# A change to a kernel

A Trainium2 kernel in raw Bass. Each change is traced through the code before it is run; then its result is given, and at the end why.

## The inputs

From the reference program:

~~~python
kernel_name = 'mk_hybrid_d1_jaxref_r8_079c1e'
~~~

The reference program's inputs, by name, type and shape:

~~~text
L0_attn_a_x: float32 [16, 512, 128]
L0_attn_a_norm_w: float32 [128]
L0_attn_a_in_proj_w: float32 [512, 128]
L0_attn_a_conv_w: float32 [256, 4]
L0_attn_a_conv_b: float32 [256]
L0_attn_a_x_proj_w: float32 [40, 256]
L0_attn_a_dt_w: float32 [256, 8]
L0_attn_a_dt_b: float32 [256]
L0_attn_a_A_log: float32 [256, 16]
L0_attn_a_Dp: float32 [256]
L0_attn_a_out_proj_w: float32 [128, 256]
L0_attn_a_ff_w1: float32 [128, 128]
L0_attn_a_ff_b1: float32 [128]
L0_attn_a_ff_w2: float32 [128, 128]
L0_attn_a_ff_b2: float32 [128]
L0_attn_a_ff_ln_w: float32 [128]
L0_attn_a_ff_ln_b: float32 [128]
L0_attn_b_W_in: float32 [128, 128]
L0_attn_b_b_in: float32 [128]
L0_attn_b_B_mat: float32 [128, 16]
L0_attn_b_C_mat: float32 [16, 128]
L0_attn_b_W_B: float32 [128, 128]
L0_attn_b_b_B: float32 [128]
L0_attn_b_W_D: float32 [128, 128]
L0_attn_b_b_D: float32 [128]
L0_attn_b_W_out: float32 [128, 128]
L0_attn_b_b_out: float32 [128]
L0_attn_b_W_ig: float32 [128, 16]
L0_attn_b_b_ig: float32 [16]
L0_attn_b_W_fg: float32 [128, 16]
L0_attn_b_b_fg: float32 [16]
L0_attn_b_gamma: float32 [128]
L0_attn_b_beta: float32 [128]
L0_ffn_w_q: float32 [128, 1024]
L0_ffn_keys: float32 [8, 32, 2, 64]
L0_ffn_w_down: float32 [8192, 128]
L0_ffn_w_up: float32 [8192, 128]
~~~

## The kernel

This version passes the check below. Parts that the changes do not touch are left out, as marked.

~~~python
from contextlib import ExitStack
import concourse.bass as bass
from concourse import mybir
ALU = mybir.AluOpType
ACT = mybir.ActivationFunctionType
F32 = mybir.dt.float32
BF16 = mybir.dt.bfloat16
I32 = mybir.dt.int32
U32 = mybir.dt.uint32
AX_X = mybir.AxisListType.X
P = 128
NB, T = 16, 512
NT = T // P
DI = 256
NH = DI // P
NS = 16
# ... lines 17 to 26 left out
BC = 2 * NS
# ... lines 28 to 32 left out
NCR = 1
# ... lines 34 to 37 left out
PRE, CORE, POST = "pre", "core", "post"
OFFSET = {PRE: 1, CORE: 0, POST: -1}
DEPTH = 4
LAST_ITERATION = NB - 1 + DEPTH
LOOP_FROM, LOOP_TO = 5, 15
LATE = NB - 1
TURN = 4 * NS
# ... lines 45 to 47 left out
SLOTS = {
    "pe_turn_x": (PRE, (8,)),
    "pe_conv": (PRE, (9, 17, 22, 26)),
    "pe_xproj": (PRE, (34,)),
    "pe_rest": (PRE, (36, 39)),
    "pe_dt": (PRE, (41, 43)),
    "pe_skip": (CORE, (58,)),
# ... lines 55 to 74 left out
    "act_rstd_x": (PRE, (2,)),
    "act_rms_x": (PRE, (3,)),
    "act_keep_x": (PRE, (18,)),
    "act_norm_x": (PRE, (4,)),
    "act_turn_x": (PRE, (6,)),
    "act_conv": (PRE, (14, 20, 22, 29)),
    "act_silu": (PRE, (29, 62)),
    "act_dbl": (PRE, (35,)),
    "act_soft": (PRE, (40, 42)),
    "act_split": (PRE, (36, 38)),
    "act_exp": (PRE, (50,)),
    "act_ln": (PRE, (50,)),
# ... lines 87 to 110 left out
    "dve_stats_x": (PRE, (0,)),
    "dve_square_x": (PRE, (2,)),
    "dve_shift_x": (PRE, (4,)),
# ... lines 114 to 120 left out
    "dve_stats_b": (POST, (100,)),
    "dve_shift_b": (POST, (112,)),
    "dve_scan_b": (POST, (126,)),
    "dve_x3": (POST, (151,)),
    "dve_stats_e2": (POST, (159,)),
    "dve_shift_e2": (POST, (172,)),
    "dve_top_e2": (POST, (177, 178, 182, 184)),
    "dve_index_e2": (POST, (181, 193)),
    "dve_dot_e2": (POST, (212, 220, 234, 236)),
    "dve_weigh_e2": (POST, (229, 244)),
    "pool_delta": (PRE, (49,)),
    "pool_x3": (POST, (115,)),
# ... lines 133 to 139 stand in the diff
    "pe_ff1": (POST, (0,)),
    "pe_ff2": (POST, (10,)),
    "pe_ln_a": (POST, (14,)),
    "pe_turn_e1": (POST, (26,)),
    "pe_sim_e1": (POST, (27, 29, 40, 40)),
    "pe_flip_e1": (POST, (31, 46)),
    "pe_code_e1": (POST, (31, 48)),
    "pe_sum_e1": (POST, (80, 88)),
    "pe_turn_b": (POST, (110,)),
    "pe_xp": (POST, (110,)),
    "pe_gate": (POST, (121,)),
    "pe_y": (POST, (125,)),
# ... lines 152 to 203 left out
POOL_STATES = (1, 3, 5, 7, 9, 11, 13)
DVE_STATES = tuple(n for n in range(NS) if n not in POOL_STATES)
SUM_AT = [min(n + 1 + (n in POOL_STATES), NS - 1) for n in range(NS)]
SUM_ORDER = sorted(range(NS), key=lambda n: (SUM_AT[n], n))
def summed(n):
    return SUM_ORDER.index(n)
def offset(phase, slot):
    return OFFSET[phase] - slot // TURN
def due(stage, i, q, slot):
    phase, slots = SLOTS[stage]
    last = isinstance(i, int) and i >= LATE and stage in LAST_SLOTS
    for k, own in enumerate(slots):
        new = LAST_SLOTS[stage][1][k] if last else own
        both = last and i == LATE and new // TURN < own // TURN
        for x in (own, new) if both else (new,):
            o = offset(phase, x)
            assert -DEPTH <= o <= OFFSET[phase] and new // TURN <= own // TURN
            if x % TURN == slot and (not isinstance(i, int) or 0 <= i + o < NB):
                yield i + o, (q + o) % 2, k
def at(b, per, k=0):
    return b * per + (k + 1)
def later(b):
    return not (isinstance(b, int) and b == 0)
def in_tail(site, m):
    return isinstance(m, int) and m >= (NB - 1 if site == 1 else TAIL_E2)
def at_end(site, m, half):
    return site == 2 and isinstance(m, int) and m == NB - 1 and half == 1
def second(b):
    return not (isinstance(b, int) and b < 2)
def phases(i):
    return {p for p, o in OFFSET.items() if p != POST and 0 <= i + o < NB}
def run_pipeline(eng, iteration):
# ... lines 236 to 238 left out
    every = {PRE, CORE}
# ... lines 240 to 244 left out
def build(nc, A):
    with ExitStack() as ctx:
        def sb(name, shape, dt=F32):
            return ctx.enter_context(nc.sbuf_tensor(name, shape, dt))
        def sem(name):
            return ctx.enter_context(nc.semaphore(name))
        ident = sb("ident", [P, P])
        pick = sb("pick", [P, BC], BF16)
# ... lines 253 to 292 left out
        xrT = sb("xrT", [P, NK - 1 + T])
        ucs = [sb(f"ucs{q}", [P, 2 * NH, T]) for q in range(2)]
        split = [sb(f"split{q}", [P, T], BF16) for q in range(2)]
        delta = [sb(f"delta{q}", [P, NH, T]) for q in range(2)]
        du = [sb(f"du{q}", [P, NH, T]) for q in range(2)]
        st0, mv0 = sb("st0", [P, NT, 6]), sb("mv0", [P, NT, 2])
        ln0, rs0, m20, rr0, s20 = (sb(n, [P, NT]) for n in ("ln0", "rs0", "m20", "rr0", "s20"))
        dA = sb("dA", [P, NDA, NH, T])
        hp = sb("hp", [P, NP, NH, T])
        c_row = sb("c_row", [P, NCR, T])
        outT, h1T, x_res = (sb(n, [P, T]) for n in ("outT", "h1T", "x_res"))
# ... lines 304 to 310 left out
        xnbT = sb("xnbT", [P, T])
        xpT, gates = (sb(n, [P, T]) for n in ("xpT", "gates"))
        off0, offx, offB = (sb(n, [P, NT]) for n in ("off0", "offx", "offB"))
        class Experts:
            def __init__(self, n, copies):
# ... lines 316 to 318 left out
                self.xnT = sb(f"xnT{n}", [P, T])
# ... lines 320 to 326 left out
                self.index = sb(f"index{n}", [P, NT, HEADS], U32)
# ... lines 328 to 361 left out
        b_ps = ctx.enter_context(nc.psum_tensor("b_ps", [P, 1, T], F32))
        c_ps = ctx.enter_context(nc.psum_tensor("c_ps", [P, 1, T], F32))
        fed_ps = ctx.enter_context(nc.psum_tensor("fed_ps", [P, NH, T], F32))
        ysum = ctx.enter_context(nc.psum_tensor("ysum", [P, NH, T], F32))
        bank = [ctx.enter_context(nc.psum_tensor(f"bank{k}", [P, T], F32)) for k in range(2)]
# ... lines 367 to 372 left out
        first_gates = sem("first_gates")
# ... lines 374 to 397 left out
        rest_mm = sem("rest_mm")
        part2 = sem("part2")
        split_done = sem("split_done")
        dt_mm = sem("dt_mm")
        dt_sb = sem("dt_sb")
        dt_exp = sem("dt_exp")
        dt_log = sem("dt_log")
        delta_done = sem("delta_done")
        du_done = sem("du_done")
        decays = sem("decays")
        b_spread = sem("b_spread")
        c_spread = sem("c_spread")
# ... lines 410 to 416 stand in the diff
        xres_loaded = sem("xres_loaded")
        a_out = sem("a_out")
        a_out_sb = sem("a_out_sb")
        a_h1 = sem("a_h1")
        a_h1_sb = sem("a_h1_sb")
        a_z = sem("a_z")
        a_stats = sem("a_stats")
        a_logged = sem("a_logged")
        a_rstd = sem("a_rstd")
        a_scaled = sem("a_scaled")
        x1_done = sem("x1_done")
        b_stats = sem("b_stats")
# ... lines 429 to 463 left out
        all_x = e2.rows[:].rearrange("p t h d -> p (t h d)").rearrange("p (b a d) -> p b a d", b=NB, a=NT)
        def everywhere(row):
            return row.partition_broadcast(P)
        first_loads = [
            (in_t, A["in_proj_t"]), (taps.rearrange("p k d -> p (k d)"), everywhere(A["taps"])),
            (norm_w[:], A["norm_w"]), (conv_b[:], A["conv_b"]), (dt_b[:], A["dt_b"]), (decay[:], A["A_log"]),
        ]
        first_padded = [
            (w_xproj[:, :, DT0:DT0 + DR], A["xproj_t"][:, :, 0:DR]), (w_dt[DT0:DT0 + DR, :], A["dt_w_t"]),
        ] + [(w_xproj[:, :, r:r + BC], A["xproj_t"][:, :, DR:DR + BC]) for r in PART]
        loads = [
            (wq_t, A["wq_t"]), (key_t, A["key_t"]), (wb_t, A["wb_t"]), (d_skip[:], A["Dp"]),
            (ln_w, everywhere(A["ln_w"])), (ln_b[:], everywhere(A["ln_b"])),
            (gamma, everywhere(A["gamma"])), (beta[:], everywhere(A["beta"])),
            (w_out[:], A["out_t"]), (w_ff1[:], A["ff1_t"]),
            (w_ff2[:], A["ff2_t"]), (w_xp[:], A["W_in"]),
            (w_d[:], A["W_D"]), (w_y[:], A["W_out"]), (b_ff1[:], A["b1"]),
            (b_ff2[:], A["b2"]), (b_xp[:], A["b_in"]), (b_y[:], A["b_out"]), (b_d[:], A["b_D"]),
            (b_wb[:], A["b_B"]), (b_mat[:], A["B_mat"]),
            (w_gate[:, IG:IG + NS], A["W_ig"]), (w_gate[:, FG:FG + NS], A["W_fg"]),
            (w_c[IG:IG + NS, :], A["C_mat"]), (b_gate[IG:IG + NS, :], A["b_ig"]),
            (b_gate[FG:FG + NS, :], A["b_fg"]),
# ... lines 486 to 488 left out
        with nc.Block() as setup:
            @setup.sync
            def _(sp):
                sp.dma_start(x_in[:], A["x"][0]).then_inc(x_loaded, 16)
                for dst, src in first_loads[1::2]:
                    sp.dma_start(dst, src).then_inc(first_in, 16)
                sp.wait_ge(cleared, 1)
                for dst, src in first_padded[1::2]:
                    sp.dma_start(dst, src).then_inc(first_in, 16)
# ... lines 498 to 518 left out
            def _(dve):
# ... lines 520 to 522 left out
                for tile in (xrT, split[0], split[1], gates):
# ... lines 524 to 530 left out
                dve.wait_ge(cleared, 1)
                nc.vector.tensor_tensor(pick[:], ident[:, 0:BC], ident[:, PART[1]:PART[1] + BC],
                                        ALU.add).then_inc(cleared, 1)
                dve.wait_ge(cleared, 2)
                nc.vector.tensor_tensor(pick[:], pick[:], ident[:, PART[2]:PART[2] + BC], ALU.add)
            @setup.scalar
            def _(act):
                for dst, src in first_loads[0::2]:
                    act.dma_start(dst, src).then_inc(first_in, 16)
                act.wait_ge(cleared, 1)
                for dst, src in first_padded[0::2]:
                    act.dma_start(dst, src).then_inc(first_in, 16)
        def multiplied(c, n):
# ... lines 544 to 556 stand in the diff
                        sp.dma_start(dst, src).then_inc(weights_in, 16)
                b = {p: i + o for p, o in OFFSET.items()}
                if PRE in has:
                    n = b[PRE]
                    if later(n):
                        sp.wait_ge(p_normed, at(n - 1, 1))
                        sp.wait_ge(p_kept, at(n - 1, 1))
# ... lines 564 to 575 stand in the diff
                        else:
                            sp.wait_ge(all_kept, 16 * NB)
                        sp.dma_start(x_res[:].rearrange("p (a d) -> p a d", a=NT),
                                     A["x_shifted"][m]).then_inc(xres_loaded, 16)
                    for m, r, _ in due("sp_store", i, q, slot):
                        if at_end(2, m, 1):
                            sp.wait_ge(e2.added, at(m, 2, 0))
                            sp.dma_start(A["y"][m][:, 0:HALF, :], x3[r][:, 0:HALF, :]).then_inc(stored, 16)
                            for t in range(HALF, NT):
                                sp.wait_ge(e2.end_tile, t - HALF + 1)
                                sp.dma_start(A["y"][m][:, t:t + 1, :], x3[r][:, t:t + 1, :]).then_inc(stored, 16)
                            continue
                        sp.wait_ge(e2.added, at(m, 2, 1))
                        sp.dma_start(A["y"][m], x3[r][:]).then_inc(stored, 16)
            run_pipeline(sp, iteration)
            sp.wait_ge(stored, 16 * (NB + HALF))
        @block.tensor
        def _(pe):
# ... lines 594 to 598 left out
            def fill(k, i, m, stage, step, s, per, nth=0):
                phase, slots = SLOTS[stage]
                busy[k] = (s, per, nth, m - i if isinstance(i, int) else offset(phase, slots[step]))
# ... lines 602 to 654 left out
            def fold_keys(groups):
                pe.wait_ge(weights_in, 16 * LOADS)
                for g in groups:
                    nc.tensor.matmul(ysum[:, 1, g * KEYS:(g + 1) * KEYS], wq_t[:, g, :], key_t[:, g, :],
# ... lines 659 to 670 left out
            def first_batch():
                pe.wait_ge(p_normed, 1)
                for t in range(NT):
                    mm = nc.tensor.transpose(ysum[:, 1, t * P:(t + 1) * P], xr[:, t, :], ident[:])
# ... lines 675 to 677 left out
                for k in range(NH):
                    for tap in range(NK):
                        mm = nc.tensor.matmul(bank[k][:], w_taps[:, tap, k * P:(k + 1) * P], xrT[:, tap:tap + T],
                                              start=(tap == 0), stop=(tap == NK - 1))
                    mm.then_inc(conv_mm, 1)
                for k in range(NH):
                    nc.tensor.matmul(fed_ps[:, k, :], w_res[:, k * P:(k + 1) * P], xrT[:, NK - 1:NK - 1 + T],
                                     start=True, stop=True).then_inc(conv_mm, 1)
                pe.wait_ge(silu_done, 1)
                for j in range(NH):
                    mm = nc.tensor.matmul(ysum[:, 0, :], w_xproj[:, j, :], ucs[0][:, j, :], start=(j == 0),
                                          stop=(j == NH - 1))
                mm.then_inc(dbl_mm, 1)
                pe.wait_ge(first_gates, 1)
                nc.tensor.matmul(bank[0][:], w_dt[BX:, 0:P], gates[BX:, :], start=True, stop=True).then_inc(dt_mm, 1)
                pe.wait_ge(dbl_sb, 1)
                nc.tensor.matmul(ysum[:, 0, :], minus[:], split[0][:], start=False, stop=True,
# ... lines 695 to 697 left out
                nc.tensor.matmul(ysum[:, 0, :], minus[:], split[0][:], start=False, stop=True,
# ... lines 699 to 702 left out
                nc.tensor.matmul(b_ps[:, 0, :], pick[:, 0:1].to_broadcast([P, P]), split[0][:], start=True,
# ... lines 704 to 706 left out
            def iteration(i, q, has):
# ... lines 708 to 710 left out
                if isinstance(i, int) and i == -1:
                    first_batch()
                    return
                if isinstance(i, int) and i == 1:
                    pe.wait_ge(cleared, 8)
                b = {p: i + o for p, o in OFFSET.items()}
                def spread_b(c, part, n):
                    if n:
                        pe.wait_ge(fed, at(c, NS, n - 1))
                    else:
                        pe.wait_ge(split_done, at(c, 1))
                        if later(c):
                            pe.wait_ge(fed, at(c - 1, NS, NS - 1))
# ... lines 724 to 740 stand in the diff
                            pe.wait_ge(y_gated, at(c - 1, 1))
                        if isinstance(i, int) and i == 0 and n == 1:
                            pe.wait_ge(cleared, 7)
                        for k in [x for x in SUM_ORDER if SUM_AT[x] == n]:
                            pe.wait_ge(*multiplied(c, k))
                            for j in range(NH):
                                mm = nc.tensor.matmul(ysum[:, j, :], ident[:], hp[:, BUFFER[k], j, :],
                                                      start=(k == SUM_ORDER[0]), stop=(k == SUM_ORDER[-1]))
                            mm.then_inc(y_sum, 1)
                    for m, r, _ in due("pe_skip", i, q, slot):
                        pe.wait_ge(silu_done, at(m, 2, 0))
                        for j in range(NH):
                            nc.tensor.matmul(ysum[:, j, :], w_skip[:, j, :], ucs[r][:, j, :], start=False, stop=False)
# ... lines 754 to 764 left out
                    for m, r, k in due("pe_conv", i, q, slot):
# ... lines 766 to 769 left out
                        if k < NH:
                            for tap in range(NK):
                                mm = nc.tensor.matmul(bank[0][:], w_taps[:, tap, k * P:(k + 1) * P],
                                                      xrT[:, tap:tap + T], start=(tap == 0), stop=(tap == NK - 1))
                        else:
                            mm = nc.tensor.matmul(bank[0][:], w_res[:, (k - NH) * P:(k - NH + 1) * P],
                                                  xrT[:, NK - 1:NK - 1 + T], start=True, stop=True)
# ... lines 777 to 786 left out
                    for m, r, k in due("pe_rest", i, q, slot):
                        claim(0, i)
                        nc.tensor.matmul(bank[0][:], minus[:], split[r][:], start=False, stop=True,
# ... lines 790 to 798 left out
                    if isinstance(i, int) and i == 0 and slot == BIAS_SLOT:
# ... lines 800 to 805 left out
                    if PRE in has and slot == TURN - 4:
                        spread_b(b[PRE], split[1 - q], 0)
# ... lines 808 to 880 left out
        def _(act):
# ... lines 882 to 897 left out
            def squared(k, out, total, s, m):
                if later(m):
# ... lines 900 to 909 left out
            def experts_norm(e, rows, r, m):
                act.wait_ge(e.shifted, at(m, 1))
                if e.copies == 1 and later(m):
                    act.wait_ge(e.turned, at(m - 1, 1))
                    act.wait_ge(e.dotted, at(m - 1, NT, NT - 1))
                elif e.copies == 2 and second(m):
                    act.wait_ge(e.dotted, at(m - 2, NT, NT - 1))
                normalise(e.xn[r], rows, e.rs, e.off, e.normed)
            def experts_turned(e, k, m):
                act.wait_ge(e.turned, at(m, 1))
                nc.scalar.activation(e.xnT[:], bank[k][:], ACT.Copy).then_inc(e.turned_sb, 1)
            def experts_flip(e, k, m, half):
# ... lines 922 to 924 left out
                elif later(m):
                    act.wait_ge(e.coded, at(m - 1, 2, 1))
                nc.scalar.activation(e.flip[:].rearrange("p t g -> p (t g)"), bank[k][:].bitcast(BF16),
                                     ACT.Copy).then_inc(e.flipped_sb, 1)
# ... lines 929 to 940 left out
            def experts_out(e, k, dst, m, half):
# ... lines 942 to 945 left out
                nc.scalar.activation(dst[:, tiles, :], tokens(k)[:, tiles, :], ACT.Copy).then_inc(e.added, 1)
            def experts_scale(e, m, t):
                if in_tail(e.site, m):
                    return
                if t % HALF == 0 or isinstance(m, int):
                    act.wait_ge(e.weighed, at(m, 2, t // HALF))
                for h in range(HEADS):
                    row = e.rows[:, t, h, P:2 * P]
                    op = nc.scalar.activation(row, row, ACT.Copy, scale=e.coef[:, t, h:h + 1])
                op.then_inc(e.scaled, 1)
            def first_batch():
# ... lines 957 to 962 left out
                normalise(xr, x_in, s20, offx, p_normed)
                needs(SILU)
                act.wait_ge(p_turned, 1)
                nc.scalar.activation(xrT[:, NK - 1:NK - 1 + T], ysum[:, 1, :], ACT.Copy).then_inc(p_turned_sb, 1)
                normalise(xn0[0], x_in, rs0, off0, p_kept)
                for k in range(NH):
                    act.wait_ge(conv_mm, k + 1)
                    nc.scalar.activation(ucs[0][:, k, :], bank[k][:], ACT.Identity,
                                         bias=conv_b[:, k:k + 1]).then_inc(conv_sb, 2)
                act.wait_ge(conv_sb, 2 * NH)
                nc.scalar.activation(ucs[0][:, 0:NH, :], ucs[0][:, 0:NH, :], ACT.Silu).then_inc(silu_done, 1)
                act.wait_ge(conv_mm, 2 * NH)
# ... lines 975 to 983 stand in the diff
                    act.wait_ge(first_soft, 3 * j + 1)
                    nc.scalar.activation(du[0][:, j, :], du[0][:, j, :], ACT.Exp, scale=-1.0).then_inc(first_soft, 1)
                    act.wait_ge(first_soft, 3 * j + 2)
                    nc.scalar.activation(du[0][:, j, :], du[0][:, j, :], ACT.Ln, bias=1.0).then_inc(first_soft, 1)
                act.wait_ge(first_soft, 3 * NH)
                act.sem_inc(dt_exp, 1)
                act.sem_inc(dt_log, 1)
                act.wait_ge(first_in, 16 * FIRST)
                nc.scalar.activation(decay[:], decay[:], ACT.Exp).then_inc(decay_made, 1)
                act.wait_ge(decay_made, 1)
                nc.scalar.mul(decay[:], decay[:], -1.0).then_inc(decay_made, 1)
            def iteration(i, q, has):
                if isinstance(i, int) and i == -1:
                    first_batch()
                    return
                if isinstance(i, int) and i == 1:
                    act.wait_ge(cleared, 8)
                b = {p: i + o for p, o in OFFSET.items()}
                def decays_of(n):
                    c = b[CORE]
                    needs(EXP_AND_LN)
                    if n == 0:
                        act.wait_ge(decay_made, 2)
                        act.wait_ge(delta_done, at(c, 1))
                    if n >= NDA:
                        act.wait_ge(scanned, at(c, NS, n - NDA))
                    elif later(c):
                        act.wait_ge(scanned, at(c - 1, NS, NS + n - NDA))
                    for j in range(NH):
                        op = nc.scalar.activation(dA[:, n % NDA, j, 1:T], delta[q][:, j, 1:T], ACT.Exp,
                                                  scale=decay[:, j, n:n + 1])
                    op.then_inc(decays, 1)
                for slot in range(TURN):
                    n, part = divmod(slot, TURN // NS)
# ... lines 1018 to 1032 stand in the diff
                        inverse_root(mv0[:, :, 1], ln0, rs0, p_logged, at(m, 2, 0), p_rstd)
                    for m, r, _ in due("act_rms_x", i, q, slot):
                        needs(EXP_AND_LN)
                        act.wait_ge(p_square, at(m, 2, 1))
                        inverse_root(m20[:], ln0, rr0, p_logged, at(m, 2, 1), p_rstd)
                    for m, r, _ in due("act_out", i, q, slot):
                        act.wait_ge(a_out, at(m, 1))
                        if later(m):
                            act.wait_ge(x1_done, at(m - 1, 1))
                        nc.scalar.activation(outT[:], bank[1][:], ACT.Identity,
                                             bias=b_ff2[:, 0:1]).then_inc(a_out_sb, 1)
                    for m, r, _ in due("act_tanh", i, q, slot):
                        needs(GELU_AND_TANH)
# ... lines 1046 to 1055 left out
                    for m, r, _ in due("act_keep_x", i, q, slot):
                        act.wait_ge(p_offset, at(m, 1))
                        if second(m):
                            act.wait_ge(a_out, at(m - 2, 1))
                        normalise(xn0[r], x_in, rs0, off0, p_kept)
                    for m, r, _ in due("act_norm_x", i, q, slot):
                        act.wait_ge(p_shifted, at(m, 1))
                        if later(m):
                            act.wait_ge(p_turned, at(m - 1, 1))
                        normalise(xr, x_in, s20, offx, p_normed)
                    for m, r, _ in due("act_rstd_a", i, q, slot):
                        needs(EXP_AND_LN)
                        act.wait_ge(a_z, at(m, 1))
                        if second(m):
# ... lines 1070 to 1072 left out
                    for m, r, _ in due("act_rstd_c", i, q, slot):
                        needs(EXP_AND_LN)
                        act.wait_ge(b_z, at(m, 1))
                        if second(m):
# ... lines 1077 to 1085 left out
                    for m, r, _ in due("act_turn_x", i, q, slot):
                        act.wait_ge(p_turned, at(m, 1))
                        nc.scalar.activation(xrT[:, NK - 1:NK - 1 + T], bank[0][:], ACT.Copy).then_inc(p_turned_sb, 1)
                    for m, r, k in due("act_conv", i, q, slot):
                        act.wait_ge(conv_mm, at(m, 2 * NH, k))
                        if k == 0 and second(m):
                            act.wait_ge(a_out, at(m - 2, 1))
                        if k < NH:
                            op = nc.scalar.activation(ucs[r][:, k, :], bank[0][:], ACT.Identity,
                                                      bias=conv_b[:, k:k + 1])
                        else:
                            op = nc.scalar.activation(ucs[r][:, k, :], bank[0][:], ACT.Copy)
                        op.then_inc(conv_sb, 1)
                    for m, r, k in due("act_silu", i, q, slot):
                        needs(SILU)
                        half = slice(k * NH, (k + 1) * NH)
                        act.wait_ge(conv_sb, at(m, 2 * NH, (k + 1) * NH - 1))
                        nc.scalar.activation(ucs[r][:, half, :], ucs[r][:, half, :], ACT.Silu).then_inc(silu_done, 1)
# ... lines 1104 to 1109 stand in the diff
                        for p in PART[k + 1:]:
                            op = nc.scalar.activation(split[r][p:p + BC, :], bank[0][p:p + BC, :], ACT.Copy)
                        op.then_inc((part2, split_done)[k], 1)
                    for m, r, k in due("act_soft", i, q, slot):
# ... lines 1114 to 1119 stand in the diff
                    for m, r, _ in due("act_exp", i, q, slot):
                        needs(EXP_AND_LN)
                        act.wait_ge(dt_sb, at(m, NH, NH - 1))
                        nc.scalar.activation(du[r][:], du[r][:], ACT.Exp, scale=-1.0).then_inc(dt_exp, 1)
                    for m, r, _ in due("act_ln", i, q, slot):
                        needs(EXP_AND_LN)
                        act.wait_ge(dt_exp, at(m, 1))
                        nc.scalar.activation(du[r][:], du[r][:], ACT.Ln, bias=1.0).then_inc(dt_log, 1)
                    for m, r, t in due("act_scale_e1", i, q, slot):
                        experts_scale(e1, m, t)
                    for m, r, k in due("act_out_e1", i, q, slot):
                        if k == 0 and later(m) and not in_tail(1, m):
                            act.wait_ge(x3_done, at(m - 1, 1))
# ... lines 1133 to 1137 left out
                    for m, r, _ in due("act_norm_b", i, q, slot):
                        act.wait_ge(b_shifted, at(m, 1))
                        if later(m):
                            act.wait_ge(x3_done, at(m - 1, 1))
                        normalise(xnb, x1[r] if in_tail(1, m) else x2, rsB, offB, b_normed)
                    for m, r, _ in due("act_turn_b", i, q, slot):
                        act.wait_ge(b_turned, at(m, 1))
                        nc.scalar.activation(xnbT[:], bank[1][:], ACT.Copy).then_inc(b_turned_sb, 1)
# ... lines 1146 to 1174 left out
        def _(dve):
# ... lines 1176 to 1195 left out
            def experts_top(e, k, n, t):
                half, place = divmod(t, HALF)
# ... lines 1198 to 1202 left out
                elif later(n):
                    dve.wait_ge(e.flipped, at(n - 1, 2, 1))
                dve.wait_ge(e.topped, at(n, NT, t))
                nc.vector.tensor_tensor(e.mask[:, place, :].rearrange("p (g k) -> p g k", g=GR), sims,
                                        e.top[:, t, :].unsqueeze(2).to_broadcast([P, GR, KEYS]),
                                        ALU.is_equal).then_inc(e.masked, 1)
            def experts_index(e, k, n, half):
# ... lines 1210 to 1221 left out
                nc.vector.tensor_scalar(e.index[:, tiles, :], e.code[:, tiles, :], 0.5,
                                        float(KEYS * KEYS - 1) + 127 * (KEYS + 1) / 2, ALU.mult,
                                        ALU.add).then_inc(e.indexed, 1)
            def experts_dot(e, r, n, t):
                for h in range(HEADS):
                    if h % PACK == 0:
                        dve.wait_ge(e.fetched[2 * t + h // PACK], (n + 1) * (16 * PACK))
                    row = e.rows[:, t, h, 0:P]
                    op = nc.vector.tensor_tensor_reduce(row, row, e.xn[r][:, t, :], 1.0, 0.0, ALU.mult, ALU.add,
# ... lines 1231 to 1238 left out
            def pile_rows(e, n, half, dst, residual):
                dve.wait_ge(e.weighed, at(n, 2, half))
                first = NB - 1 if e is e1 else TAIL_E2
# ... lines 1242 to 1253 left out
            def last_tile(e, r, n, t, dst):
                for pack in range(HEADS // PACK):
# ... lines 1256 to 1259 left out
                    for h in heads:
                        row = e.rows[:, t, h, 0:P]
                        op = nc.vector.tensor_tensor_reduce(row, row, e.xn[r][:, t, :], 1.0, 0.0, ALU.mult, ALU.add,
# ... lines 1263 to 1304 left out
            def copy_folds():
                dve.wait_ge(folded, 1)
                nc.vector.tensor_copy(w_sim[:], ysum[:, 1, :])
# ... lines 1308 to 1315 left out
                nc.vector.tensor_tensor(b_bx[0:NS, :], b_bx[0:NS, :], bank[1][BX:BX + NS, 2:3],
                                        ALU.subtract).then_inc(cleared, 1)
            def first_batch():
                dve.wait_ge(x_loaded, 16)
                statistics(x_in, st0, mv0, p_stats, 1)
                dve.wait_ge(p_rstd, 1)
                nc.vector.tensor_tensor(m20[:], mv0[:, :, 1], rs0[:], ALU.mult).then_inc(p_square, 1)
                negative_mean(off0, mv0, rs0, p_offset)
                dve.wait_ge(p_square, 1)
                nc.vector.tensor_tensor(m20[:], m20[:], rs0[:], ALU.mult).then_inc(p_square, 1)
                dve.wait_ge(p_rstd, 2)
                nc.vector.tensor_tensor(s20[:], rs0[:], rr0[:], ALU.mult)
                dve.wait_ge(p_offset, 1)
# ... lines 1329 to 1335 stand in the diff
                nc.vector.tensor_copy(split[0][PART[2]:PART[2] + BC, :], ysum[PART[2]:PART[2] + BC, 0, :]).then_inc(part2, 1)
                dve.wait_ge(rest_mm, 2)
                nc.vector.tensor_copy(split[0][PART[2]:PART[2] + BC, :], ysum[PART[2]:PART[2] + BC, 0, :]).then_inc(split_done, 1)
                for j in range(NH):
                    dve.wait_ge(first_soft, 3 * j + 3)
                    dve.wait_ge(dt_sb, j + 1)
                    op = nc.vector.tensor_tensor(delta[0][:, j, :], delta[0][:, j, :], du[0][:, j, :], ALU.add)
                    op.then_inc(first_delta, 1)
                    dve.wait_ge(first_delta, j + 1)
                    op = nc.vector.tensor_tensor(du[0][:, j, :], delta[0][:, j, :], ucs[0][:, j, :], ALU.mult)
                    op.then_inc(first_du, 1)
                dve.wait_ge(first_delta, NH)
                dve.sem_inc(delta_done, 1)
                dve.wait_ge(first_du, NH)
                dve.sem_inc(du_done, 1)
            def iteration(i, q, has):
                b = {p: i + o for p, o in OFFSET.items()}
                def feed(c, src, n):
# ... lines 1354 to 1358 left out
                    elif later(c):
                        dve.wait_ge(scanned, at(c - 1, NS, NS - 1))
                    nc.vector.tensor_tensor(fed_ps[:], src[:], b_ps[:].to_broadcast([P, NH, T]),
                                            ALU.mult).then_inc(fed, 1)
                if isinstance(i, int) and i == -1:
                    first_batch()
                    feed(0, du[0], 0)
                    return
                for slot in range(TURN):
                    n, part = divmod(slot, TURN // NS)
                    if CORE in has and part == 0:
                        c = b[CORE]
                        flat = hp[:, BUFFER[n], :, :].rearrange("p a b -> p (a b)")
                        dve.wait_ge(decays, at(c, NS, n))
                        dve.wait_ge(fed, at(c, NS, n))
                        before = [k for k in range(n) if BUFFER[k] == BUFFER[n]]
                        if before:
                            dve.wait_ge(y_sum, at(c, NS, summed(before[-1])))
                        elif later(c):
                            dve.wait_ge(y_sum, at(c - 1, NS, summed(max(k for k in range(NS) if BUFFER[k] == BUFFER[n]))))
                        nc.vector.tensor_tensor_scan(flat, dA[:, n % NDA, :, :].rearrange("p a b -> p (a b)"),
                                                     fed_ps[:].rearrange("p a b -> p (a b)"), 0.0, ALU.mult,
                                                     ALU.add).then_inc(scanned, 1)
                    if CORE in has and part == 1 and n + 1 < NS:
                        feed(b[CORE], du[q], n + 1)
# ... lines 1384 to 1390 stand in the diff
                        dve.wait_ge(p_rstd, at(m, 2, 1))
                        nc.vector.tensor_tensor(s20[:], rs0[:], rr0[:], ALU.mult)
                        dve.wait_ge(p_offset, at(m, 1))
                        nc.vector.tensor_tensor(offx[:], off0[:], rr0[:], ALU.mult).then_inc(p_shifted, 1)
                    if isinstance(i, int) and i == 0 and slot == COPY_SLOT:
                        copy_folds()
                    if isinstance(i, int) and i == 0 and slot == LATE_BIAS_SLOT:
                        late_biases()
                    for m, r, t in due("dve_dot_e1", i, q, slot):
                        experts_dot(e1, r, m, t)
                    for m, r, t in due("dve_dot_e2", i, q, slot):
                        if at_end(2, m, t // HALF):
# ... lines 1403 to 1405 left out
                    for m, r, _ in due("dve_x3", i, q, slot):
                        if in_tail(2, m):
                            dve.wait_ge(b_turned, at(m, 1))
                            nc.vector.tensor_tensor(xnb[:], (x1[r] if in_tail(1, m) else x2)[:],
                                                    beta[:].unsqueeze(1).to_broadcast([P, NT, P]),
# ... lines 1411 to 1414 left out
                        if second(m):
# ... lines 1416 to 1427 left out
                    for m, r, _ in due("dve_x1", i, q, slot):
# ... lines 1429 to 1431 left out
                        if second(m):
# ... lines 1433 to 1444 left out
                    for m, r, _ in due("dve_stats_x", i, q, slot):
                        dve.wait_ge(x_loaded, (m + 1) * 16)
                        if later(m):
# ... lines 1448 to 1479 left out
                if PRE in has:
                    feed(b[PRE], du[1 - q], 0)
                if CORE in has:
                    c = b[CORE]
                    dve.wait_ge(y_sum, at(c, NS, NS - 1))
                    dve.wait_ge(silu_done, at(c, 2, 1))
                    nc.vector.tensor_tensor(ucs[q][:, 0:NH, :], ysum[:], ucs[q][:, NH:2 * NH, :],
# ... lines 1487 to 1489 left out
        def _(pool):
            def fetch(e, n, part):
                t, first = part // 2, part % 2 * PACK
                if part >= 2:
                    pool.wait_ge(e.fetched[part - 2], (n + 1) * (16 * PACK))
                if part % (2 * HALF) == 0:
# ... lines 1496 to 1498 left out
                    elif later(n):
                        pool.wait_ge(e.summed, at(n - 1, 2, t // HALF))
                    elif e is e2:
                        pool.wait_ge(all_kept, 16 * NB)
                pool.sem_inc(e.opened, 1)
                for h in range(first, first + PACK):
                    pool.indirect_dma_start(
                        e.rows[:, t, h, :], None, A["experts"],
                        bass.IndirectOffsetOnAxis(ap=e.index[:, t, h:h + 1], axis=0)).then_inc(e.fetched[part], 16)
            def iteration(i, q, has):
                if isinstance(i, int) and i == 0:
                    pool.wait_ge(weights_in, 16 * LOADS)
                if isinstance(i, int) and i == 1:
                    pool.wait_ge(cleared, 8)
                b = {p: i + o for p, o in OFFSET.items()}
                for slot in range(TURN):
                    n, part = divmod(slot, TURN // NS)
# ... lines 1516 to 1525 stand in the diff
                        pool.tensor_tensor(all_x[:, n], all_x[:, n], ln_b[:].unsqueeze(1).to_broadcast([P, NT, P]),
                                           ALU.add).then_inc(all_shifted, 1)
                    for m, r, _ in due("pool_x3", i, q, slot):
                        if in_tail(2, m):
                            continue
                        pool.wait_ge(e1.added, at(m, 2, 1))
                        pool.wait_ge(b_turned, at(m, 1))
                        pool.tensor_tensor(xnb[:], (x1[r] if in_tail(1, m) else x2)[:], beta[:].unsqueeze(1).to_broadcast([P, NT, P]),
                                           ALU.add).then_inc(c_shift, 1)
                    for m, r, _ in due("pool_delta", i, q, slot):
                        if isinstance(m, int) and m == 0:
                            continue
                        pool.wait_ge(dt_log, at(m, 1))
                        pool.tensor_tensor(delta[r][:], delta[r][:], du[r][:], ALU.add).then_inc(delta_done, 1)
                        pool.wait_ge(delta_done, at(m, 1))
                        if second(m):
                            pool.wait_ge(fed, at(m - 2, NS, NS - 1))
                        pool.tensor_tensor(du[r][:], delta[r][:], ucs[r][:, 0:NH, :], ALU.mult).then_inc(du_done, 1)
                    for m, r, k in due("pool_fetch_e2", i, q, slot):
                        if CORE in has and n:
                            pool.wait_ge(scanned, at(b[CORE], NS, n - 1))
                        fetch(e2, m, k)
                    for m, r, k in due("pool_fetch_e1", i, q, slot):
                        if CORE in has and n:
                            pool.wait_ge(scanned, at(b[CORE], NS, n - 1))
                        fetch(e1, m, k)
            run_pipeline(pool, iteration)
def kernel(**inputs):
# ... lines 1554 to 1564 left out
    data = {
        "x": a("x"),
        "in_proj_t": a("in_proj_w").T,
        "taps": a("conv_w").T.reshape(NK * DI),
        "norm_w": a("norm_w")[:, None],
        "conv_b": halves(a("conv_b"))[:, :, 0],
        "xproj_t": halves(a("x_proj_w").T),
        "dt_w_t": a("dt_w").T,
# ... lines 1573 to 1575 left out
        "out_t": halves(a("out_proj_w").T),
        "ff1_t": a("ff_w1").T, "b1": a("ff_b1")[:, None],
        "ff2_t": a("ff_w2").T, "b2": a("ff_b2")[:, None],
        "ln_w": a("ff_ln_w"), "ln_b": a("ff_ln_b"),
        "W_in": b("W_in"), "b_in": b("b_in")[:, None],
        "wb_t": b("W_B").T, "b_B": b("b_B")[:, None], "B_mat": b("B_mat"), "C_mat": b("C_mat"),
        "W_D": b("W_D"), "b_D": b("b_D")[:, None], "W_out": b("W_out"), "b_out": b("b_out")[:, None],
        "W_ig": b("W_ig"), "b_ig": b("b_ig")[:, None], "W_fg": b("W_fg"), "b_fg": b("b_fg")[:, None],
        "gamma": b("gamma"), "beta": b("beta"),
        "wq_t": f("w_q").T.reshape(GR, DK, P).transpose(1, 0, 2),
        "key_t": f("keys").transpose(3, 2, 0, 1).reshape(DK, GR, KEYS),
        "experts": np.concatenate([f("w_down"), f("w_up")], axis=1),
    }
    data = {k: np.ascontiguousarray(v) for k, v in data.items()}
    nc = bacc.Bacc("TRN2", target_bir_lowering=False, num_devices=1)
    tensors = {k: nc.dram_tensor("in_" + k, v.shape, mybir.dt.from_np(v.dtype), kind="ExternalInput").ap()
               for k, v in data.items()}
# ... lines 1593 to 1598 stand in the diff
~~~

## The check

Each version is built for the chip and then run in the instruction-level simulator with its race detector on. The run must end, and the outputs must be finite and agree with the reference within bounds. A version can fail by a data race, a semaphore race, a deadlock, NaN or inf, wrong values, a read of memory that it has not written, or a refusal by the build. The simulator fills memory that was never written with NaN and refuses most reads of bytes that still belong to an earlier tile.

## Change 1, to the kernel above

~~~diff
--- before.py
+++ after.py
@@ -133,7 +133,7 @@
     "pool_fetch_e1": (POST, (43, 44, 49, 53, 56, 60, 64, 71)),
     "pool_fetch_e2": (POST, (191, 204, 208, 211, 214, 216, 226, 234)),
     "sp_xres": (POST, (2,)),
-    "sp_store": (POST, (216,)),
+    "sp_store": (POST, (255,)),
 }
 LAST_SLOTS = {
     "pe_out": (POST, (0,)),
@@ -410,7 +410,9 @@
         fed = sem("fed")
         scanned = sem("scanned")
         read_out = sem("read_out")
-        c_kept = sem("c_kept")
+        c_out = sem("c_out")
+        c_stored = sem("c_stored")
+        c_loaded = sem("c_loaded")
         pool_read = sem("pool_read")
         y_sum = sem("y_sum")
         y_gated = sem("y_gated")
@@ -544,13 +546,13 @@
             if n in POOL_STATES:
                 return pool_read, at(c, len(POOL_STATES), POOL_STATES.index(n))
             return read_out, at(c, len(DVE_STATES), DVE_STATES.index(n))
-        def c_used(c, n):
-            if n in POOL_STATES:
-                return c_kept, at(c, len(POOL_STATES), POOL_STATES.index(n))
-            return multiplied(c, n)
+        def loaded(c, k):
+            return c * (16 * len(POOL_STATES)) + 16 * (k + 1)
         block = ctx.enter_context(nc.Block())
         @block.sync
         def _(sp):
+            def c_at(c, k):
+                return A["c_rows"][c][NS + POOL_STATES[k]].partition_broadcast(P)
             def iteration(i, q, has):
                 if isinstance(i, int) and i == -1:
                     for dst, src in loads:
@@ -564,12 +566,29 @@
                     if later(n):
                         sp.dma_start(x_in[:], A["x"][n]).then_inc(x_loaded, 16)
                 if isinstance(i, int) and i == 0:
+                    sp.wait_ge(c_stored, 16)
+                    sp.dma_start(c_row[:, 0, :], c_at(0, 0)).then_inc(c_loaded, 16)
                     for n in range(NB):
                         sp.dma_start(all_x[:, n], A["x"][n]).then_inc(all_loaded, 16)
-                    for n in range(NB):
+                for slot in range(TURN):
+                    n, part = divmod(slot, TURN // NS)
+                    if CORE in has and part == 0 and n in POOL_STATES:
+                        k = POOL_STATES.index(n)
+                        read = at(b[CORE], len(POOL_STATES), k)
+                        if k + 1 < len(POOL_STATES):
+                            row = c_at(b[CORE], k + 1)
+                            sp.wait_ge(pool_read, read)
+                            sp.dma_start(c_row[:, 0, :], row).then_inc(c_loaded, 16)
+                        elif PRE in has:
+                            row = c_at(b[PRE], 0)
+                            sp.wait_ge(pool_read, read)
+                            sp.dma_start(c_row[:, 0, :], row).then_inc(c_loaded, 16)
+                    if isinstance(i, int) and i == 0 and part == TURN // NS - 1:
                         sp.wait_ge(all_shifted, n + 1)
                         sp.dma_start(A["x_shifted"][n], all_x[:, n]).then_inc(all_kept, 16)
-                for slot in range(TURN):
+                    for m, r, _ in due("act_dbl", i, q, slot):
+                        sp.wait_ge(c_out, at(m, 1))
+                        sp.dma_start(A["c_rows"][m], du[r][0:BC, 1, :]).then_inc(c_stored, 16)
                     for m, r, _ in due("sp_xres", i, q, slot):
                         if later(m):
                             sp.wait_ge(x1_done, at(m - 1, 1))
@@ -724,17 +743,19 @@
                     nc.tensor.matmul(b_ps[:, 0, :], pick[:, n:n + 1].to_broadcast([P, P]), part[:],
                                      start=True, stop=True).then_inc(b_spread, 1)
                 def spread_c(c, part, n):
-                    if n:
-                        pe.wait_ge(*c_used(c, n - 1))
+                    k = DVE_STATES.index(n)
+                    if k:
+                        pe.wait_ge(read_out, at(c, len(DVE_STATES), k - 1))
                     elif later(c):
-                        pe.wait_ge(*c_used(c - 1, NS - 1))
+                        pe.wait_ge(read_out, at(c - 1, len(DVE_STATES), len(DVE_STATES) - 1))
                     nc.tensor.matmul(c_ps[:, 0, :], pick[:, NS + n:NS + n + 1].to_broadcast([P, P]), part[:],
                                      start=True, stop=True).then_inc(c_spread, 1)
                 for slot in range(TURN):
                     n, part = divmod(slot, TURN // NS)
                     if CORE in has and part == 0:
                         c = b[CORE]
-                        spread_c(c, split[q], n)
+                        if n in DVE_STATES:
+                            spread_c(c, split[q], n)
                         if n + 1 < NS:
                             spread_b(c, split[q], n + 1)
                         if n == 1 and later(c):
@@ -975,9 +996,12 @@
                 nc.scalar.activation(ucs[0][:, NH:2 * NH, :], fed_ps[:], ACT.Silu).then_inc(silu_done, 1)
                 act.wait_ge(dbl_mm, 1)
                 nc.scalar.activation(gates[DT0:, :], ysum[DT0:, 0, :], ACT.Copy).then_inc(first_gates, 1)
+                nc.scalar.activation(du[0][0:BC, 1, :], ysum[0:BC, 0, :], ACT.Copy).then_inc(c_out, 1)
                 needs(EXP_AND_LN)
                 for j in range(NH):
                     act.wait_ge(dt_mm, j + 1)
+                    if j == 1:
+                        act.wait_ge(c_stored, 16)
                     nc.scalar.activation(du[0][:, j, :], bank[j][:], ACT.Abs, bias=dt_b[:, j:j + 1]).then_inc(first_soft, 1)
                     nc.scalar.activation(delta[0][:, j, :], bank[j][:], ACT.Relu,
                                          bias=dt_b[:, j:j + 1]).then_inc(dt_sb, 1)
@@ -1018,15 +1042,6 @@
                     if CORE in has and part == 0:
                         for k in range(LEAD + 1) if n == 0 else [n + LEAD] if n + LEAD < NS else []:
                             decays_of(k)
-                        if n in POOL_STATES:
-                            c, k = b[CORE], POOL_STATES.index(n)
-                            act.wait_ge(c_spread, at(c, NS, n))
-                            if k >= NCR:
-                                act.wait_ge(pool_read, at(c, len(POOL_STATES), k - NCR))
-                            elif later(c):
-                                act.wait_ge(pool_read, at(c - 1, len(POOL_STATES), len(POOL_STATES) + k - NCR))
-                            nc.scalar.activation(c_row[:, k % NCR, :], c_ps[:, 0, :],
-                                                 ACT.Copy).then_inc(c_kept, 1)
                     for m, r, _ in due("act_rstd_x", i, q, slot):
                         needs(EXP_AND_LN)
                         act.wait_ge(p_stats, at(m, 2, 1))
@@ -1104,6 +1119,9 @@
                     for m, r, _ in due("act_dbl", i, q, slot):
                         act.wait_ge(dbl_mm, at(m, 1))
                         nc.scalar.activation(gates[DT0:, :], bank[0][DT0:, :], ACT.Copy)
+                        if second(m):
+                            act.wait_ge(fed, at(m - 2, NS, NS - 1))
+                        nc.scalar.activation(du[r][0:BC, 1, :], bank[0][0:BC, :], ACT.Copy).then_inc(c_out, 1)
                         nc.scalar.activation(split[r][:], bank[0][:], ACT.Copy).then_inc(dbl_sb, 1)
                     for m, r, k in due("act_split", i, q, slot):
                         act.wait_ge(rest_mm, at(m, 2, k))
@@ -1114,6 +1132,8 @@
                         act.wait_ge(dt_mm, at(m, NH, k))
                         if k == 0 and second(m):
                             act.wait_ge(fed, at(m - 2, NS, NS - 1))
+                        if k == 1:
+                            act.wait_ge(c_stored, (m + 1) * 16)
                         nc.scalar.activation(du[r][:, k, :], bank[0][:], ACT.Abs, bias=dt_b[:, k:k + 1])
                         nc.scalar.activation(delta[r][:, k, :], bank[0][:], ACT.Relu,
                                              bias=dt_b[:, k:k + 1]).then_inc(dt_sb, 1)
@@ -1329,7 +1349,7 @@
                 nc.vector.tensor_tensor(offx[:], off0[:], rr0[:], ALU.mult).then_inc(p_shifted, 1)
                 scale_taps()
                 fold_biases()
-                dve.wait_ge(first_gates, 1)
+                dve.wait_ge(c_out, 1)
                 nc.vector.tensor_copy(split[0][:], ysum[:, 0, :]).then_inc(dbl_sb, 1)
                 dve.wait_ge(rest_mm, 1)
                 nc.vector.tensor_copy(split[0][PART[1]:PART[1] + BC, :], ysum[PART[1]:PART[1] + BC, 0, :])
@@ -1384,7 +1404,7 @@
                     if CORE in has and part == 2 and n in DVE_STATES:
                         c = b[CORE]
                         state = hp[:, BUFFER[n], :, :]
-                        dve.wait_ge(c_spread, at(c, NS, n))
+                        dve.wait_ge(c_spread, at(c, len(DVE_STATES), DVE_STATES.index(n)))
                         dve.wait_ge(scanned, at(c, NS, n))
                         nc.vector.tensor_tensor(state, state, c_ps[:].to_broadcast([P, NH, T]), ALU.mult).then_inc(read_out, 1)
                     for m, r, _ in due("dve_shift_x", i, q, slot):
@@ -1516,10 +1536,10 @@
                     if CORE in has and part == 0 and n in POOL_STATES:
                         c, k = b[CORE], POOL_STATES.index(n)
                         pool.wait_ge(scanned, at(c, NS, n))
-                        pool.wait_ge(c_kept, at(c, len(POOL_STATES), k))
+                        pool.wait_ge(c_loaded, loaded(c, k))
                         state = hp[:, BUFFER[n], :, :]
                         pool.tensor_tensor(state, state,
-                                           c_row[:, k % NCR, :].unsqueeze(1).to_broadcast([P, NH, T]),
+                                           c_row[:, 0, :].unsqueeze(1).to_broadcast([P, NH, T]),
                                            ALU.mult).then_inc(pool_read, 1)
                     if isinstance(i, int) and i == 0 and part == SHIFT_PART:
                         pool.wait_ge(all_loaded, 16 * NB)
@@ -1593,6 +1613,7 @@
     tensors["x"] = tensors["x"].rearrange("b (t p) d -> b p t d", p=P)
     y = nc.dram_tensor("y", (NB, T, P), F32, kind="ExternalOutput").ap()
     tensors["y"] = y.rearrange("b (t p) d -> b p t d", p=P)
+    tensors["c_rows"] = nc.dram_tensor("c_rows", (NB, BC, T), F32, kind="Internal").ap()
     tensors["x_shifted"] = nc.dram_tensor("x_shifted", (NB, P, NT, P), F32, kind="Internal").ap()
     build(nc, tensors)
     return run_bass_kernel_spmd(nc, [{"in_" + k: v for k, v in data.items()}], core_ids=[0]).results[0]["y"]
~~~

### Trace

1. The diff in order.
 - `sp_store` moves from POST 216 to POST 255.
 - `c_kept` goes; `c_out`, `c_stored`, `c_loaded` arrive.
 - `c_used` gives way to `loaded(c, k)` = 112c + 16(k+1).
 - SP gains `c_at`, loads into `c_row`, a store of `du[r][0:BC, 1, :]` to `c_rows[m]`, and `x_shifted` stores spread over the slots of i = 0.
 - PE runs `spread_c` for `DVE_STATES` only.
 - ACT `first_batch` and `act_dbl` copy 32 rows into du; both soft stages wait on `c_stored` before du half 1.
 - ACT loses its `c_ps` to `c_row` copy, with its `c_spread` and `pool_read` waits.
 - DVE waits `c_out` in place of `first_gates`, and `c_spread` by DVE index.
 - Pool waits `c_loaded`.
 - DRAM tensor `c_rows` (16, 32, 512) F32.

2. `sp_store`: 216 // 64 = 255 // 64 = 3, so the offset stays -4, at slot 63 instead of 24. The assert `-DEPTH <= o` holds. `dve_x3` (151) handles batch m+2 at i = m+5, slot 23, after the store of m at i = m+4, slot 63. The move also matters for blocking: `dve_weigh_e2` at 244 is slot 52, so a store at slot 24 would hold SP past the new loads. Slot 63 follows the last load, at slot 52. Any `LAST_SLOTS` entry for this stage is left out, so its order against slot 63 at i = 15 cannot be checked.

3. Who writes the rows of C? `w_xproj[:, :, r:r + BC]` is filled at each r in PART, and `pick` starts from `ident[:, 0:BC]`, so rows 0..31 of the product hold B then C. `spread_c` picks NS + n; `c_at` reads row NS + POOL_STATES[k], row 17 for k = 0 and 29 for k = 6. The values are the full F32 product instead of the sum of bf16 parts, which is not less accurate.

4. First batch. ACT waits `dbl_mm`, copies gates, then writes `du[0][0:BC, 1, :]` and raises `c_out` to 1. DVE waits `c_out` before it reads the same `ysum` bank, so the two readers do not collide. PE accumulates into `ysum` only after `dbl_sb`, which DVE raises later. PE's `first_gates` wait leads to `bank[0]`, another bank. Closed.

5. Does SP issue the store of batch 0 at i = -1? The printed SP body continues after the weight loads; `due("act_dbl")` has o = 1, so m = 0 at slot 35, with r = 0 for parity 1. It waits `c_out` >= 1 and stores; the first 16 of `c_stored` arrive. ACT at j = 1 waits 16 before writing `du[0][:, 1, :]`. Nothing in the printed SP lines before slot 35 depends on that ACT step.

6. Later batches, say m = 6 at i = 5. `act_dbl` waits `fed` for batch 4's last state before touching du[0]. That feed is the last reader, and it follows Pool's du product, so WAR closes. In the same bank, the du copy precedes the split copy that raises `dbl_sb`; ScalarE is a strict FIFO in the Trainium skill's PSUM page, and the sequence of reads ends in that signalled instruction. `act_soft` k = 0 writes half 0 only; k = 1 waits `c_stored` 112, the whole of stores 0..6. Store 7 needs `c_out` 8, which ACT raises later, so no later store can fill the count early.

7. Loads. At i = 0 SP waits `c_stored` 16 and loads row 17; `c_loaded` becomes 16. Pool at n = 1 waits `loaded(0, 0)` = 16 and raises `pool_read` to 1; SP at slot 4 waits 1 and loads k = 1, giving 32. At n = 13 Pool waits 112, `pool_read` = 7, and SP loads k = 0 of the next batch, reaching 128 = `loaded(1, 0)`. Each load waits for the reader of the one before, so one DMA is in flight per count and `c_row` is never overwritten under Pool. At i = 15 PRE is absent and no load follows: 16 · 112 = 1792 in all.

8. Suspicion: the load at slot 52 reads `c_rows[b[PRE]]`, stored from slot 35, and SP does not wait on `c_stored` there. The Trainium skill's DMA page states that two DMAs of one engine are not ordered, so queue order does not help. The printed chain: ACT's `act_soft` k = 1 (slot 42) waits `c_stored` (m+1)·16; `act_ln` (50) raises `dt_log` after it; Pool's `pool_delta` (49) waits `dt_log` at m; Pool's product for n = 13 (slot 52) then waits on `scanned` and raises `pool_read`; SP waits that value. Pool also waits `delta_done` before its du product, then queues the state product. So the store has landed before the load. Batch 0, where `pool_delta` continues, is covered by the explicit wait at i = 0.

9. `x_shifted` at i = 0: SP waits `all_shifted` n+1 at slot 4n+3, while Pool shifts at SHIFT_PART of the same n. Does it lock? Pool at slot 12 needs the load SP issued at slot 4; SP at 11 needs the third shift, which Pool does before slot 12. SP at slot 35 needs ACT slot 35 for batch 1; Pool's load for n = 9 was issued at slot 28 and for n = 11 follows at slot 36. Pool's slot 49 needs ACT 42, which needs SP 35. No backward edge shows. All 16 stores are issued by slot 63, before `sp_xres` of m = 0 at i = 1 waits `all_kept` 256.

10. PE: `DVE_STATES` is 0, 2, 4, 6, 8, 10, 12, 14, 15, nine entries. For n = 2, k = 1 waits `read_out` of index 0; the next batch's n = 0 waits index 8, state 15. `c_spread` rises nine times a batch, and DVE waits at(c, 9, index). At c = 1, state 0 both sides give 10. `c_ps` is now touched by PE and DVE alone.

11. Removed ACT waits: did another ACT write lean on `pool_read`? du and delta have `fed`, reached through Pool's product and DVE's feed; ucs has `a_out`; `xnb` has `x3_done`. None of the printed ACT writes touches hp or `c_row`. Split rewrites follow `dbl_mm`, which PE issues after its older spreads.

12. Legality: Pool's operands are SBUF; ACT reads PSUM partitions 0..31 into SBUF; DMA moves SBUF and DRAM with matching F32 shapes, the broadcast being on the source. SBUF does not grow.

13. The riskiest access is the unguarded-looking load of `c_rows[b[PRE]]`, closed by `act.wait_ge(c_stored, (m + 1) * 16)` through `dt_log` and `pool_read`. What remains open is the hidden tail timetable around the later store slot. The forecast is that the version passes.

Verdict before the run: it passes the check (chance of passing: 77 in 100).

### Result

The version passed the check.

## Why change 1 passed

A near version deadlocked:

~~~text
DeadlockException: Deadlock detected!
simulate(): machine quiescent with 62 timeline(s) still parked — deadlock:
  core 0 I-10167: parked on SemWait { wait: SyncWait { sync_type: semaphore, id: 218, ant_name: Some("c_loaded"), wait_mode: sem_ge_imm, wait_value: Some(528), wait_reg: None }, receive_overhead_ns: 35 }
  core 0 I-1750: parked on SemWait { wait: SyncWait { sync_type: semaphore, id: 219, ant_name: Some("pool_read"), wait_mode: sem_ge_imm, wait_value: Some(33), wait_reg: None }, receive_overhead_ns: 29 }
[cut]
~~~

From that version to this one:

~~~diff
--- before.py
+++ after.py
@@ -134,5 +134,5 @@
     "pool_fetch_e2": (POST, (191, 204, 208, 211, 214, 216, 226, 234)),
     "sp_xres": (POST, (2,)),
-    "sp_store": (POST, (216,)),
+    "sp_store": (POST, (255,)),
 }
 LAST_SLOTS = {
~~~

It could most easily break on SP's queue, which now carries both the `c_row` loads and a store that waits on the second experts. At slot 216 the store of batch 0 falls due at i = 4, slot 24, and waits `sp.wait_ge(e2.added, at(m, 2, 1))`, a value of 2. Parked there, SP cannot reach slot 28, where it issues the k = 4 load of batch 4.

The message fits this. 528 is `loaded(4, 4)`, the wait before Pool's state 9 at slot 36. 33 is `at(4, 7, 4)`, the product that Pool never starts; its waiter is likely PE, through `multiplied`. SP's own wait is not among the lines shown.

The cycle closes on Pool. The last part of `pool_fetch_e2`, 234, falls at slot 42 of the same iteration, behind the parked wait, and `dve_weigh_e2` at 244 (slot 52) needs those rows before `e2.added` can reach 2.

`"sp_store": (POST, (255,))` keeps offset -4 but stands at slot 63, after the last load at slot 52. The rule comes from the code: an in-order queue must not wait on work that needs its own later instruction.

On a chip. No chip run of this version is shown, and a pass in the simulator leaves that open.

The trace in hindsight. The forecast was right. Step 2 decided it: it placed the store at slot 63 and saw that slot 24 "would hold SP past the new loads". It did not follow the cycle through Pool's fetch at slot 42. Step 8 closed the other large risk, the `c_rows` load, through `c_stored`, `dt_log` and `pool_read`.

Step 2 left open whether `LAST_SLOTS` has a hidden entry for this stage, and step 13 kept the doubt about the tail; the pass settles it for this run in the simulator. Step 9 relied on `SHIFT_PART`, whose value is left out, though any part of the same n gives its order.

To carry over. When loads that another engine needs are added to a queue that also holds a store, check each blocking wait on that queue: the work that satisfies it must not depend on a load queued behind it.
